# A change to a kernel

A Trainium2 kernel in raw Bass. Each change is traced through the code before it is run; then its result is given, and at the end why.

## The inputs

From the reference program:

~~~python
kernel_name = 'mk_conv_attn_hybrid_d2_conv_nhwc256_r4_6891e7'
~~~

The reference program's inputs, by name, type and shape:

~~~text
x: float32 [32, 16, 16, 64]
L0_conv_w_q: float32 [1, 1, 64, 256]
L0_conv_w_k: float32 [1, 1, 64, 256]
L0_conv_w_v: float32 [1, 1, 64, 256]
L0_conv_w_local: float32 [3, 3, 256, 256]
L0_conv_b_local: float32 [256]
L0_conv_w_out: float32 [1, 1, 256, 64]
L0_conv_b_out: float32 [64]
L1_attn_gamma: float32 [64]
L1_attn_beta: float32 [64]
L1_attn_Wq: float32 [64, 256]
L1_attn_Wk: float32 [64, 256]
L1_attn_Wv: float32 [64, 256]
L1_attn_Wg: float32 [64, 256]
L1_attn_bg: float32 [256]
L1_attn_Wo: float32 [256, 64]
L1_attn_bo: float32 [64]
L1_ffn_router_w: float32 [8, 64]
L1_ffn_w1: float32 [8, 682, 64]
L1_ffn_w2: float32 [8, 64, 682]
L1_ffn_w3: float32 [8, 682, 64]
~~~

## The kernel

This version passes the check below. Parts that the changes do not touch are left out, as marked.

~~~python
from contextlib import ExitStack
import concourse.bass as bass
from concourse import mybir
F32 = mybir.dt.float32
F32R = mybir.dt.float32r
ALU = mybir.AluOpType
ACT = mybir.ActivationFunctionType
AX = mybir.AxisListType
P = 128
BATCH, SIDE, C = 32, 16, 64
L = SIDE * SIDE
TOK = BATCH * L
# ... lines 13 to 19 left out
class Steps:
    def __init__(self, engine, sem, per=0):
        self.engine, self.sem, self.per = engine, sem, per
        self.base, self.n = 0, 0
    def round(self, i):
        assert self.per == 0 or self.n in (0, self.per), (self.n, self.per)
        self.base, self.n = i * self.per, 0
# ... lines 27 to 29 left out
    def settle(self):
        self.engine.wait_ge(self.sem, self.base + self.n)
    def then(self, ins):
        self.did(ins)
        self.settle()
class Shared:
    pass
def allocate(nc, ctx):
    def sb(name, shape, dt=F32):
        return ctx.enter_context(nc.sbuf_tensor(name, shape, dt))
    s = Shared()
    s.ident = sb("ident", [P, P])
    s.x1 = sb("residual", [P, TILES, C])
    s.mean_of_group = sb("mean_of_group", [P, P])
    s.fold = sb("fold", [P, C])
    return s
def constants(nc, s, sem):
    done, filled = sem("constants_done"), sem("constants_filled")
    with nc.Block() as block:
        @block.gpsimd
        def _(eng):
            eng.memset(s.ident[:, :], 0.0).then_inc(filled, 1)
            eng.wait_ge(filled, 1)
            eng.affine_select(out=s.ident[:, :], in_=s.ident[:, :], compare_op=ALU.not_equal, fill=1.0,
                              base=0, pattern=[[-1, P]], channel_multiplier=1).then_inc(done, 1)
            eng.memset(s.mean_of_group[:, :], 1.0 / (2 * L)).then_inc(done, 1)
            eng.memset(s.fold[:, :], 0.0).then_inc(filled, 1)
            for half in range(2):
                eng.wait_ge(filled, 2 + half)
                eng.affine_select(out=s.fold[:, :], in_=s.fold[:, :], compare_op=ALU.not_equal, fill=1.0,
                                  base=-half * C, pattern=[[-1, C]], channel_multiplier=1).then_inc(filled, 1)
            eng.wait_ge(filled, 4)
            eng.wait_ge(done, 2)
def conv_weights(nc, ctx, s, a, sem):
    def sb(name, shape, dt=F32):
        return ctx.enter_context(nc.sbuf_tensor(name, shape, dt))
    s.score_w = sb("score_w", [P, 2, 2, C])
    s.value_w = sb("value_w", [P, 2, 2, 2, C])
    s.tap_w = sb("tap_w", [P, TAPS, 2, C], F32R)
    s.conv_bias = sb("conv_bias", [P, 1])
    with ExitStack() as own:
        def tmp(name, shape, dt=F32):
            return own.enter_context(nc.sbuf_tensor(name, shape, dt))
# ... lines 73 to 88 left out
        with nc.Block() as block:
# ... lines 90 to 157 left out
            def _(eng):
# ... lines 159 to 164 left out
                eng.tensor_tensor(s.conv_bias[0:C, :], psB[0:C, 1, 256:257], b_out[:, :], ALU.add).then_inc(dve_did, 1)
# ... lines 166 to 169 left out
def group_norm(nc, s, sem):
    with ExitStack() as own:
        def tmp(name, shape, dt=F32):
            return own.enter_context(nc.sbuf_tensor(name, shape, dt))
# ... lines 174 to 187 left out
        def spread(t):
            return t[:, :, :].unsqueeze(3).to_broadcast([P, BATCH, groups, 2])
        with nc.Block() as block:
            @block.tensor
            def _(eng):
                eng.wait_ge(x_in, 16 * 2 * WIN)
                for k, t in enumerate((x, sq)):
                    for q in range(PARTS):
                        if k == 1:
                            eng.wait_ge(squares, 1)
                        for h in range(2):
                            first = 2 * q * per + h
                            last = eng.matmul(ps[:, k, q, :], s.mean_of_group[:, :], t[:, first:2 * (q + 1) * per:2, :],
# ... lines 201 to 209 left out
            def _(eng):
                mine = Steps(eng, dve_did)
                for q in range(PARTS):
                    eng.wait_ge(sums, q + 1)
                    mine.did(eng.tensor_reduce(mean[:, q * per:(q + 1) * per, :],
                                               ps[:, 0, q, :].rearrange("p (b g e) -> p b g e", g=groups, e=2), AX.X, ALU.add))
# ... lines 216 to 219 left out
                for q in range(PARTS):
                    eng.wait_ge(sums, PARTS + q + 1)
                    mine.did(eng.tensor_reduce(var[:, q * per:(q + 1) * per, :],
                                               ps[:, 1, q, :].rearrange("p (b g e) -> p b g e", g=groups, e=2), AX.X, ALU.add))
                mine.settle()
                eng.tensor_scalar(var[:, :, :], var[:, :, :], 1e-5, None, ALU.add).then_inc(var_ready, 1)
# ... lines 226 to 228 left out
                for h in range(2):
                    eng.tensor_tensor(half(s.xn, h), half(x, h), spread(rstd), ALU.mult).then_inc(normed, 1)
def newton(eng, mine, y, v, t):
    mine.then(eng.tensor_tensor(t, y, y, ALU.mult))
    mine.then(eng.tensor_tensor(t, t, v, ALU.mult))
    mine.then(eng.tensor_scalar(t, t, -0.5, 1.5, ALU.mult, ALU.add))
    mine.then(eng.tensor_tensor(y, y, t, ALU.mult))
def conv_attention(nc, s, a, sem):
    with ExitStack() as own:
        def tmp(name, shape, dt=F32):
            return own.enter_context(nc.sbuf_tensor(name, shape, dt))
# ... lines 240 to 273 left out
        def there(n):
            return sym(n) or 0 <= n < BATCH
        def rows(half):
            return slice(half * C, (half + 1) * C)
        with nc.Block() as block:
            @block.sync
            def _(eng):
# ... lines 281 to 283 left out
                def stage(n, par):
                    wait(eng, turned_n, n - 1)
                    eng.dma_start(staged[par][:, :, :], s.xn[:, bass.ds(2 * n, 2), :]).then_inc(staged_n[par], 16)
# ... lines 287 to 293 left out
            def _(eng):
# ... lines 295 to 302 left out
                def padded(n, par):
                    eng.wait_ge(xw_n, n + 1)
                    wait(eng, conv_n, n - 1)
                    for t in range(2):
                        eng.tensor_tensor(interior(par, t), squares(par, t),
                                          one[:, 0:1].unsqueeze(2).unsqueeze(3).to_broadcast([P, WIN, 2, WIN]), ALU.mult).then_inc(hi_n, 1)
# ... lines 309 to 312 left out
                def normalize(n, e):
# ... lines 314 to 316 left out
                    eng.tensor_tensor(probs[e][:, :, :], shifted[e][:, :, :],
                                      rden[e][:, :].unsqueeze(2).to_broadcast([P, HEADS, WTOK]), ALU.mult).then_inc(prob_n, 1)
# ... lines 319 to 410 left out
            def _(eng):
# ... lines 412 to 431 left out
                def evict(n):
                    eng.wait_ge(o_n, n + 1)
                    eng.activation(s.conv[:, bass.ds(n * L, L)], ps_c[:, 0:L], ACT.Identity, bias=s.conv_bias[:, 0:1]).then_inc(evict_n, 1)
# ... lines 435 to 454 left out
            def _(eng):
# ... lines 456 to 465 left out
                def maximum(n, e):
                    eng.wait_ge(s_n, n + 1)
                    eng.tensor_reduce(mx[e][:, :], scores(e), AX.X, ALU.max).then_inc(max_n, 1)
                def shift(n, e):
                    eng.wait_ge(max_n, 2 * n + e + 1)
                    wait(eng, prob_n, 2 * n + e - 1)
                    eng.tensor_tensor(shifted[e][:, :, :], scores(e),
                                      mx[e][:, :].unsqueeze(2).to_broadcast([P, HEADS, WTOK]), ALU.subtract).then_inc(sub_n, 1)
                def sums(n, e):
                    eng.wait_ge(exp_n, 2 * n + e + 1)
                    eng.tensor_reduce(den[e][:, :], shifted[e][:, :, :], AX.X, ALU.add).then_inc(den_n, 1)
# ... lines 477 to 495 left out
def axial_weights(nc, s, a, sem):
    with ExitStack() as own:
        def tmp(name, shape, dt=F32):
            return own.enter_context(nc.sbuf_tensor(name, shape, dt))
        raw = tmp("proj_raw", [P, 4, HC])
        loads, kept, scaled, split_n = sem("proj_loads"), sem("kept_loads"), sem("proj_scaled"), sem("proj_split")
        with nc.Block() as block:
# ... lines 503 to 520 left out
            def _(eng):
                eng.wait_ge(loads, 16 * 8)
                eng.tensor_scalar(raw[:, 0, :], raw[:, 0, :], D ** -0.5 * L ** -0.5, None, ALU.mult).then_inc(scaled, 1)
# ... lines 524 to 532 left out
def sym(n):
    return not isinstance(n, int)
def wait(eng, semaphore, n):
    if sym(n) or n > 0:
        eng.wait_ge(semaphore, n)
# ... lines 538 to 543 left out
def ln_center(eng, mine, b, center_n):
    mine.then(eng.tensor_reduce(b.sum[:, :], b.x[:, :, :], AX.X, ALU.add))
    mine.then(eng.tensor_scalar(b.sum[:, :], b.sum[:, :], 1.0 / C, None, ALU.mult))
    eng.tensor_tensor(b.xc[:, :, :], b.x[:, :, :], b.sum[:, :].unsqueeze(2).to_broadcast([P, PAIR, C]), ALU.subtract).then_inc(center_n, 1)
def ln_variance(eng, mine, b, sq_n, sq_wait, var_n):
    eng.wait_ge(sq_n, sq_wait)
    mine.then(eng.tensor_reduce(b.var[:, :], b.sq[:, :, :], AX.X, ALU.add))
    eps = 1e-5
    eng.tensor_scalar(b.var[:, :], b.var[:, :], (1 + eps) / C, eps * eps, ALU.mult, ALU.add).then_inc(var_n, 1)
def ln_scale(eng, mine, b, roots_n, root_wait, center_n):
# ... lines 554 to 557 left out
    mine.then(eng.tensor_tensor(b.xc[:, :, :], b.xc[:, :, :], b.rstd[:, :].unsqueeze(2).to_broadcast([P, PAIR, C]), ALU.mult))
# ... lines 559 to 566 left out
def axial_scores(nc, s, sem):
    with ExitStack() as own:
        def tmp(name, shape, dt=F32):
            return own.enter_context(nc.sbuf_tensor(name, shape, dt))
# ... lines 571 to 598 left out
        with nc.Block() as block:
            @block.gpsimd
            def _(eng):
# ... lines 602 to 605 left out
                def keep(m):
                    eng.wait_ge(res_n, m + 1)
                    eng.tensor_copy(s.x1[:, bass.ds(m * PAIR, PAIR), :], b.x[:, :, :]).then_inc(kept_n, 1)
                def body(m, par, half, norms, projects):
                    if norms:
                        wait(eng, f_n, m - 1)
                        eng.tensor_copy(staged[par][:, :, :], by_position[:, bass.ds(4 * PAIR * m, 4 * PAIR), :]).then_inc(staged_n, 1)
                    if projects:
                        keep(m - 1)
# ... lines 615 to 631 left out
            def _(eng):
# ... lines 633 to 648 left out
                def project(g):
# ... lines 650 to 652 left out
                    for m in range(4):
                        for k in range(2):
                            last = eng.matmul(ps_qk[m][:, :], s.proj[k][:, m // 2, (m % 2) * P:(m % 2 + 1) * P],
                                              s.xt[:, bass.ds(g * GTOK, GTOK)], start=(k == 0), stop=(k == 1))
# ... lines 657 to 665 left out
                def body(m, par, half, norms, projects):
# ... lines 667 to 671 left out
                    if sym(m) or m >= 3:
# ... lines 673 to 684 left out
            def _(eng):
# ... lines 686 to 691 left out
                def body(m, par, half, norms, projects):
                    if projects:
                        for j in range(2):
                            eng.wait_ge(x_n, 2 * m - 1 + j)
                            eng.activation(s.xt[:, bass.ds((2 * m - 2 + j) * GTOK, GTOK)], ps_x[j][:, :], ACT.Copy).then_inc(xt_n, 1)
# ... lines 697 to 714 left out
            def _(eng):
# ... lines 716 to 721 left out
                def body(m, par, half, norms, projects):
# ... lines 723 to 725 left out
                    if norms:
# ... lines 727 to 729 left out
                        eng.tensor_tensor(b.x[:, :, :], s.x1[:, bass.ds(m * PAIR, PAIR), :],
                                          ps_f[:, :].rearrange("p (t c) -> p t c", t=PAIR), ALU.add).then_inc(res_n, 1)
# ... lines 732 to 742 left out
                    if norms:
                        mine.then(eng.tensor_tensor(b.xc[:, :, :], b.xc[:, :, :], s.gamma[:, :].unsqueeze(1).to_broadcast(wide), ALU.mult))
                        eng.tensor_tensor(b.xc[:, :, :], b.xc[:, :, :], s.beta[:, :].unsqueeze(1).to_broadcast(wide), ALU.add).then_inc(z_n, 1)
# ... lines 746 to 757 left out
                mine.then(eng.tensor_reduce(top[:, :], att[:, :, :], AX.X, ALU.max))
                eng.tensor_tensor(att[:, :, :], att[:, :, :], top[:, :].unsqueeze(2).to_broadcast([P, 2, BATCH]), ALU.subtract).then_inc(top_n, 1)
                eng.wait_ge(exp_n, 1)
                mine.then(eng.tensor_reduce(den[:, :], att[:, :, :], AX.X, ALU.add))
                mine.then(eng.reciprocal(top[:, :], den[:, :]))
                mine.then(eng.tensor_tensor(att[:, :, :], att[:, :, :], top[:, :].unsqueeze(2).to_broadcast([P, 2, BATCH]), ALU.mult))
# ... lines 764 to 769 left out
def axial_values(nc, s, sem):
    with ExitStack() as own:
        def tmp(name, shape, dt=F32):
            return own.enter_context(nc.sbuf_tensor(name, shape, dt))
# ... lines 774 to 792 left out
        with nc.Block() as block:
            @block.gpsimd
            def _(eng):
                def body(g, par):
                    wait(eng, g_n, 2 * (g - par))
                    eng.tensor_copy(xs[par][:, :], s.xt[:, bass.ds(g * GTOK, GTOK)].bitcast(F32)).then_inc(xs_n, 1)
                by_groups(eng, body)
            @block.tensor
            def _(eng):
# ... lines 802 to 840 left out
                def body(m, par, this, before):
                    if this:
                        values(m, par)
                    if before:
# ... lines 845 to 848 left out
                    if before:
# ... lines 850 to 852 left out
            def _(eng):
                def body(g, par, this, before):
# ... lines 855 to 867 left out
            def _(eng):
                def body(g, par, this, before):
# ... lines 870 to 875 left out
                    if before:
                        for m in range(2):
                            eng.wait_ge(t_n, 2 * g + m - 1)
                            eng.wait_ge(g_c, 2 * g + m - 1)
                            eng.tensor_tensor(og[1 - par][:, m, :], ps_t[m][:, :], gate[1 - par][:, m, :], ALU.mult).then_inc(og_n, 1)
                        eng.wait_ge(r_n, g)
                        wait(eng, res_n, g - 1)
                        eng.tensor_tensor(biased[:, :, :], ps_r[:, 0:GROUP * C].rearrange("p (t c) -> p t c", c=C),
                                          s.bo[:, :].unsqueeze(1).to_broadcast([P, GROUP, C]), ALU.add).then_inc(biased_n, 1)
                        eng.wait_ge(biased_n, g)
                        tiles = s.x1[:, bass.ds((g - 1) * GROUP, GROUP), :]
                        eng.tensor_tensor(tiles, tiles, biased[:, :, :], ALU.add).then_inc(res_n, 1)
                rounds(eng, body)
EXPERTS, HID = 8, 682
HCHUNK, HCHUNKS = 114, 6
HPAD = HCHUNK * HCHUNKS
PAIRS_OF_CHUNKS = HCHUNKS // 2
SLOT = 512
FTILES = 2 * TOK // SLOT + EXPERTS - 1
SLOTS = FTILES * SLOT
EXPERT_ROWS = TOK // SLOT
R = SLOT // P
ROW = C + 2
def expert_weights(nc, s, a, sem):
    with ExitStack() as own:
        def tmp(name, shape, dt=F32):
            return own.enter_context(nc.sbuf_tensor(name, shape, dt))
        w13 = [tmp(f"w13_in{i}", [HCHUNK, HCHUNKS, 2, C]) for i in range(2)]
# ... lines 904 to 909 left out
        HALF = HCHUNKS // 2
        with nc.Block() as block:
            @block.gpsimd
            def _(eng):
                for i in range(2):
                    eng.memset(w13[i][:, HCHUNKS - 1], 0.0).then_inc(zeroed, 1)
                    eng.memset(w2[i][:, HID:HPAD], 0.0).then_inc(zeroed, 1)
                for t in range(TILES):
                    for k in range(2):
                        eng.indirect_dma_start(s.slot_x[:, :], bass.IndirectOffsetOnAxis(s.slot[k][:, t:t + 1], 0),
# ... lines 920 to 922 left out
            def _(eng):
                eng.wait_ge(zeroed, 4)
                whole = (HCHUNKS - 1) * HCHUNK
                for e in range(EXPERTS):
# ... lines 927 to 929 left out
                    for m, name in enumerate(("w1", "w3")):
                        w = a[f"L1_ffn_{name}"][e]
                        eng.dma_start(w13[i][:, 0:HCHUNKS - 1, m, :], w[0:whole, :].rearrange("(k p) c -> p k c", p=HCHUNK)).then_inc(in_n[i], 16)
                        eng.dma_start(w13[i][0:HID - whole, HCHUNKS - 1, m, :], w[whole:HID, :]).then_inc(in_n[i], 16)
                    eng.dma_start(w2[i][:, 0:HID], a["L1_ffn_w2"][e]).then_inc(in_n[i], 16)
            @block.tensor
            def _(eng):
                for e in range(EXPERTS):
# ... lines 938 to 948 left out
                    for k in range(HCHUNKS):
# ... lines 950 to 952 left out
            def _(eng):
                for e in range(EXPERTS):
# ... lines 955 to 958 left out
                    eng.activation(s.w2[:, e, :, :], ps_2[i][0:HCHUNK, 0:HCHUNKS * C].rearrange("p (k c) -> p k c", c=C),
                                   ACT.Copy).then_inc(w2_n, 1)
            @block.vector
            def _(eng):
                for e in range(EXPERTS):
                    eng.wait_ge(turned, 3 * e + 2)
                    eng.tensor_copy(s.w13[:, e, HALF * HCHUNK:HPAD], ps[1][e % 2][:, 0:HALF * HCHUNK]).then_inc(second_n, 1)
def route(nc, s, a, sem):
    with ExitStack() as own:
        def tmp(name, shape, dt=F32):
            return own.enter_context(nc.sbuf_tensor(name, shape, dt))
        mean, var, rstd, root = (tmp(f"rt_{n}", [P, TILES]) for n in ("mean", "var", "rstd", "root_of_var"))
        sq = [tmp(f"rt_sq{i}", [P, QTILES, C]) for i in range(2)]
        hl = [tmp(f"rt_hl{i}", [P, QTILES, P]) for i in range(2)]
        xt = [tmp(f"rt_xt{i}", [P, GTOK]) for i in range(2)]
        probs, work = tmp("rt_probs", [P, TILES, EXPERTS]), tmp("rt_work", [P, TILES, EXPERTS])
        pick = [tmp(f"rt_pick{k}", [P, TILES, EXPERTS]) for k in range(2)]
        number = tmp("rt_number", [P, EXPERTS])
        best = [tmp(f"rt_best{k}", [P, TILES]) for k in range(2)]
        small = tmp("rt_small", [P, TILES])
        before, ones = tmp("rt_before", [P, P]), tmp("rt_ones", [P, P])
        total, ahead = tmp("rt_total", [P, EXPERTS, TILES]), tmp("rt_ahead", [P, EXPERTS, TILES])
        one_row = tmp("rt_one_row", [P, TILES])
        step = tmp("rt_step", [P, EXPERT_ROWS])
        over = tmp("rt_over", [P, EXPERTS, EXPERT_ROWS])
        count, end, start = tmp("rt_count", [P, EXPERTS]), tmp("rt_end", [P, EXPERTS]), tmp("rt_start", [P, EXPERTS])
        slot_f = tmp("rt_slot_f", [P, TILES])
# ... lines 986 to 991 stand in the diff
        center_n, sq_n, var_n, root_n, z_n, hi_n, lo_n, x_n, xt_n, l_n, twin_n = (
            sem(f"rt_{n}") for n in ("center", "sq", "var", "root", "z", "hi", "lo", "x", "xt", "logit", "second_rows"))
        const_n, max_n, exp_n, picked_n, ranked_n, slots_n, zero_n = (
            sem(f"rt_{n}") for n in ("const", "max", "exp", "picked", "ranked", "slots", "zero_slots"))
        rw_n = sem("rt_router_loads")
        filled_n, ids_n = sem("rt_filled"), sem("rt_ids")
        blank = tmp("rt_blank", [P, R, ROW])
        def quarter(q):
            return slice(q * QTILES, (q + 1) * QTILES)
        with nc.Block() as block:
            @block.sync
            def _(eng):
                for half in range(2):
                    eng.dma_start(s.router[half * C:(half + 1) * C, :], a["L1_ffn_router_w"].rearrange("e c -> c e"),
                                  allow_slow_non_contiguous=True).then_inc(rw_n, 16)
                eng.wait_ge(filled_n, 2)
                eng.dma_start(s.slot_x[:, :].rearrange("(k p r) c -> p k (r c)", p=P, r=R),
                              blank[:, :, :].rearrange("p r c -> p (r c)").unsqueeze(1).to_broadcast([P, FTILES, R * ROW])).then_inc(zero_n, 16)
# ... lines 1010 to 1012 left out
                eng.dma_start(s.summed[TOK:TOK + SLOT, :].rearrange("(p r) c -> p r c", p=P), blank[:, :, 0:C]).then_inc(zero_n, 16)
                eng.wait_ge(zero_n, 16 * 6)
            @block.gpsimd
            def _(eng):
                eng.memset(blank[:, :, :], 0.0).then_inc(filled_n, 1)
                eng.wait_ge(filled_n, 1)
                for q in range(4):
                    wait(eng, ids_n, q)
                    eng.iota(s.rows[0][q * BATCH:(q + 1) * BATCH, :, C + 1].bitcast(mybir.dt.int32), pattern=[[4, TILES]], base=q,
                             channel_multiplier=L).then_inc(ids_n, 1)
                eng.wait_ge(ids_n, 4)
                eng.tensor_copy(s.rows[1][:, :, C + 1].bitcast(mybir.dt.int32), s.rows[0][:, :, C + 1].bitcast(mybir.dt.int32)).then_inc(ids_n, 1)
                eng.wait_ge(filled_n, 1)
                eng.iota(blank[:, :, C + 1].bitcast(mybir.dt.int32), pattern=[[1, R]], base=TOK, channel_multiplier=R).then_inc(filled_n, 1)
                eng.memset(ones[:, :], 1.0).then_inc(const_n, 1)
                eng.memset(one_row[:, :], 1.0).then_inc(const_n, 1)
# ... lines 1029 to 1038 stand in the diff
                def logits(g):
                    eng.wait_ge(xt_n, g + 1)
                    for t in range(GROUP):
                        tile = g * GROUP + t
                        last = eng.matmul(ps_l[:, tile * EXPERTS:(tile + 1) * EXPERTS], xt[g % 2][:, t * P:(t + 1) * P], s.router[:, :],
                                          start=True, stop=True)
                    last.then_inc(l_n, 1)
                for g in range(GROUPS):
                    q, place = divmod(g, QTILES // GROUP)
                    if place == 0:
                        eng.wait_ge(hi_n, q + 1)
                        eng.wait_ge(lo_n, q + 1)
                    wait(eng, xt_n, g - 1)
                    for t in range(GROUP):
                        last = eng.transpose(ps_x[g % 2][:, t * P:(t + 1) * P], hl[q % 2][:, place * GROUP + t, :], s.ident[:, :])
                    last.then_inc(x_n, 1)
# ... lines 1055 to 1060 left out
                eng.matmul(ps_p[:, :], before[:, :], chosen, start=True, stop=True)
                eng.matmul(ps_c[:, :], ones[:, :], chosen, start=True, stop=True).then_inc(ranked_n, 1)
            @block.scalar
            def _(eng):
                def square(q):
                    wait(eng, var_n, q - 1)
                    eng.wait_ge(center_n, q + 1)
                    eng.activation(sq[q % 2][:, :, :], s.rows[0][:, quarter(q), 0:C], ACT.Square).then_inc(sq_n, 1)
# ... lines 1069 to 1075 left out
                for q in range(QUARTERS):
# ... lines 1077 to 1079 left out
                    eng.activation(root[:, quarter(q)], var[:, quarter(q)], ACT.Sqrt).then_inc(root_n, 1)
# ... lines 1081 to 1086 left out
                    eng.activation(hl[q % 2][:, :, 0:C].bitcast(F32R), s.rows[0][:, quarter(q), 0:C], ACT.Copy).then_inc(hi_n, 1)
                    eng.activation(s.rows[1][:, quarter(q), 0:C], s.rows[0][:, quarter(q), 0:C], ACT.Copy).then_inc(twin_n, 1)
# ... lines 1089 to 1097 left out
            def _(eng):
                mine = Steps(eng, sem("rt_norm_dve"))
                def over_channels(t, q):
                    return t[:, quarter(q)].unsqueeze(2).to_broadcast([P, QTILES, C])
                def center(q):
                    x, m = s.x1[:, quarter(q), :], mean[:, quarter(q)]
                    mine.then(eng.tensor_reduce(m, x, AX.X, ALU.add))
                    mine.then(eng.tensor_scalar(m, m, 1.0 / C, None, ALU.mult))
                    eng.tensor_tensor(s.rows[0][:, quarter(q), 0:C], x, over_channels(mean, q), ALU.subtract).then_inc(center_n, 1)
                center(0)
                center(1)
                for q in range(QUARTERS):
                    v, r, t = var[:, quarter(q)], rstd[:, quarter(q)], root[:, quarter(q)]
                    eng.wait_ge(sq_n, q + 1)
                    mine.then(eng.tensor_reduce(v, sq[q % 2][:, :, :], AX.X, ALU.add))
                    eng.tensor_scalar(v, v, 1.0 / C, 1e-5, ALU.mult, ALU.add).then_inc(var_n, 1)
# ... lines 1114 to 1118 left out
                    eng.tensor_tensor(s.rows[0][:, quarter(q), 0:C], s.rows[0][:, quarter(q), 0:C], over_channels(rstd, q),
                                      ALU.mult).then_inc(z_n, 1)
                    eng.wait_ge(hi_n, q + 1)
                    eng.tensor_tensor(hl[q % 2][:, :, C:2 * C], s.rows[0][:, quarter(q), 0:C], hl[q % 2][:, :, 0:C],
                                      ALU.subtract).then_inc(lo_n, 1)
                logits = ps_l[:, :].rearrange("p (t e) -> p t e", e=EXPERTS)
                wide = [P, TILES, EXPERTS]
                mine = Steps(eng, sem("rt_pick_dve"))
                def over_experts(t):
                    return t[:, :].unsqueeze(2).to_broadcast(wide)
                def over_tokens(t):
                    return t[:, :].unsqueeze(1).to_broadcast(wide)
                eng.wait_ge(l_n, GROUPS)
                eng.wait_ge(const_n, 6)
                mine.then(eng.tensor_reduce(small[:, :], logits, AX.X, ALU.max))
                eng.tensor_tensor(work[:, :, :], logits, over_experts(small), ALU.subtract).then_inc(max_n, 1)
                eng.wait_ge(exp_n, 1)
                mine.then(eng.tensor_reduce(small[:, :], work[:, :, :], AX.X, ALU.add))
                mine.then(eng.reciprocal(small[:, :], small[:, :]))
                mine.then(eng.tensor_tensor(probs[:, :, :], work[:, :, :], over_experts(small), ALU.mult))
                for k in range(2):
                    mine.then(eng.tensor_reduce(best[k][:, :], probs[:, :, :], AX.X, ALU.max))
                    mine.then(eng.tensor_tensor(work[:, :, :], probs[:, :, :], over_experts(best[k]), ALU.is_lt))
                    mine.then(eng.tensor_scalar(work[:, :, :], work[:, :, :], float(EXPERTS), None, ALU.mult))
                    mine.then(eng.tensor_tensor(work[:, :, :], work[:, :, :], over_tokens(number), ALU.add))
                    mine.then(eng.tensor_reduce(small[:, :], work[:, :, :], AX.X, ALU.min))
                    mine.then(eng.tensor_tensor(pick[k][:, :, :], over_tokens(number), over_experts(small), ALU.is_equal))
                    if k == 0:
                        mine.then(eng.tensor_scalar(work[:, :, :], pick[0][:, :, :], 2.0, None, ALU.mult))
                        mine.then(eng.tensor_tensor(probs[:, :, :], probs[:, :, :], work[:, :, :], ALU.subtract))
                eng.tensor_tensor(work[:, :, :], pick[0][:, :, :], pick[1][:, :, :], ALU.add).then_inc(picked_n, 1)
                mine.then(eng.tensor_tensor(small[:, :], best[0][:, :], best[1][:, :], ALU.add))
                mine.then(eng.tensor_scalar(small[:, :], small[:, :], 1e-9, None, ALU.add))
                mine.then(eng.reciprocal(small[:, :], small[:, :]))
                for k in range(2):
                    mine.did(eng.tensor_tensor(s.rows[k][:, :, C], best[k][:, :], small[:, :], ALU.mult))
                eng.wait_ge(ranked_n, 1)
                mine.then(eng.tensor_copy(total[:, :, :], ps_c[:, :].rearrange("p (t e) -> p e t", e=EXPERTS)))
                for e in range(EXPERTS):
                    mine.did(eng.tensor_tensor_scan(ahead[:, e, :], one_row[:, :], total[:, e, :], 0.0, ALU.mult, ALU.add))
                mine.settle()
                mine.then(eng.tensor_tensor(over[:, :, :], ahead[:, :, TILES - 1:TILES].to_broadcast([P, EXPERTS, EXPERT_ROWS]),
                                            step[:, :].unsqueeze(1).to_broadcast([P, EXPERTS, EXPERT_ROWS]), ALU.is_gt))
                mine.then(eng.tensor_reduce(count[:, :], over[:, :, :], AX.X, ALU.add))
                mine.then(eng.tensor_tensor_scan(end[:, :], one_row[:, 0:EXPERTS], count[:, :], 0.0, ALU.mult, ALU.add))
                mine.then(eng.tensor_tensor(start[:, :], end[:, :], count[:, :], ALU.subtract))
                mine.then(eng.tensor_scalar(start[:, :], start[:, :], float(SLOT), None, ALU.mult))
                mine.then(eng.tensor_tensor(ahead[:, :, :], ahead[:, :, :], total[:, :, :], ALU.subtract))
                mine.then(eng.tensor_tensor(ahead[:, :, :], ahead[:, :, :], start[:, :].unsqueeze(2).to_broadcast([P, EXPERTS, TILES]), ALU.add))
                mine.then(eng.tensor_tensor(probs[:, :, :], ps_p[:, :].rearrange("p (t e) -> p t e", e=EXPERTS),
                                            ahead[:, :, :].rearrange("p e t -> p t e"), ALU.add))
                for k in range(2):
                    mine.then(eng.tensor_tensor(work[:, :, :], probs[:, :, :], pick[k][:, :, :], ALU.mult))
                    mine.then(eng.tensor_reduce(slot_f[:, :], work[:, :, :], AX.X, ALU.add))
                    eng.tensor_copy(s.slot[k][:, :], slot_f[:, :]).then_inc(slots_n, 1)
                    eng.wait_ge(slots_n, k + 1)
                mine.then(eng.tensor_tensor(past[:, :, :], tile_no[:, :].unsqueeze(2).to_broadcast([P, FTILES, EXPERTS]),
                                            end[:, :].unsqueeze(1).to_broadcast([P, FTILES, EXPERTS]), ALU.is_ge))
# ... lines 1177 to 1182 stand in the diff
            return own.enter_context(nc.sbuf_tensor(name, shape, dt))
        I32, U32 = mybir.dt.int32, mybir.dt.uint32
        x = [tmp(f"ex_x{i}", [P, R, C + ROW]) for i in range(4)]
        gate = [tmp(f"ex_gate{i}", [P, R]) for i in range(4)]
        number = [tmp(f"ex_number{i}", [P, R], I32) for i in range(4)]
        xt = [tmp(f"ex_xt{i}", [P, SLOT]) for i in range(2)]
        w13 = [tmp(f"ex_w13_{i}", [P, HPAD]) for i in range(2)]
        w2 = [tmp(f"ex_w2_{i}", [HCHUNK, HCHUNKS, C]) for i in range(2)]
        act = [tmp(f"ex_act{i}", [HCHUNK, SLOT]) for i in range(2)]
        h = [tmp(f"ex_h{i}", [HCHUNK, HCHUNKS, SLOT]) for i in range(2)]
        y = tmp("ex_y", [P, SLOT])
        paced = tmp("ex_paced_by", [P, 2])
        out = [tmp(f"ex_out{i}", [P, R, C]) for i in range(2)]
        def bank(name):
            return own.enter_context(nc.psum_tensor(name, [P, 512], F32))
        ps_x, ps_o = bank("ex_ps_x"), bank("ex_ps_o")
        ps_y, ps_1, ps_3 = ([bank(f"ex_ps_{n}{i}") for i in range(2)] for n in "y13")
# ... lines 1200 to 1206 stand in the diff
        def run(eng, body, rounds=ROUNDS):
            for k in range(4):
                body(k, k, 0)
            with eng.Fori(1, rounds + 1) as i:
                for u in range(4):
                    body(4 * i + u, u, i)
            for k in range(4 + 4 * rounds, FTILES):
                body(k, k % 4, k // 4)
        def after(k, n):
# ... lines 1216 to 1221 stand in the diff
            @block.sync
            def _(eng):
                def load(k, buf):
                    rows = slot_x[bass.ds(k, 1)].rearrange("o p r c -> (o p) r c")
                    eng.dma_start(x[buf][:, :, C:C + ROW], rows).then_inc(x_in[buf], 16)
                    eng.dma_start(x[buf][:, :, 0:C], rows[:, :, 0:C]).then_inc(x_in[buf], 16)
                def body(k, buf, quarter):
                    if sym(k) or k + 4 <= LAST:
                        eng.wait_ge(gate_n, k + 1)
                        eng.wait_ge(x_n, k + 1)
                        load(k + 4, buf)
                for k in range(4):
                    load(k, k)
                run(eng, body, ROUNDS - 1)
            @block.gpsimd
# ... lines 1237 to 1260 stand in the diff
                    eng.wait_ge(x_in[buf], 32 * (quarter + 1))
                    wait(eng, xt_n, k)
                    for r in range(R):
                        last = eng.transpose(ps_x[:, r * P:(r + 1) * P], x[buf][:, r, 0:2 * C], s.ident[:, :])
                    last.then_inc(x_n, 1)
                def hidden(k, par, c):
                    if c == 0:
                        eng.wait_ge(xt_n, k + 1)
                        eng.wait_ge(w13_n, k + 1)
                    wait(eng, act_n, HCHUNKS * k + c - 1)
                    wait(eng, h_n, HCHUNKS * k + c - 1)
                    for i, (ps, done) in enumerate(((ps_1, h1_n), (ps_3, h3_n))):
                        eng.matmul(ps[c % 2][0:HCHUNK, :], w13[par][half(i), c * HCHUNK:(c + 1) * HCHUNK], xt[par][half(i), :],
                                   start=True, stop=True).then_inc(done, 1)
                def product(k, par):
                    eng.wait_ge(w2_n, k + 1)
                    wait(eng, yc_n, k - 1)
                    for pair in range(PAIRS_OF_CHUNKS):
                        eng.wait_ge(h_n, HCHUNKS * k + 2 * pair + 2)
# ... lines 1280 to 1284 left out
                def turn_out(k):
                    eng.wait_ge(yc_n, k + 1)
                    wait(eng, oc_n, k)
                    for r in range(R):
                        last = eng.matmul(ps_o[:, r * C:(r + 1) * C], y[:, r * P:(r + 1) * P], s.fold[:, :], start=True, stop=True)
                    last.then_inc(o_n, 1)
                def body(k, buf, quarter):
                    par = buf % 2
                    for c in range(HCHUNKS):
                        hidden(k, par, c)
                        if c == 1 and after(k, 1):
                            product(k - 1, 1 - par)
                        if c == 2:
                            if after(k, 2):
                                turn_out(k - 2)
                            if before_last(k):
                                turn_in(k + 1, (buf + 1) % 4, quarter + (buf + 1) // 4)
                turn_in(0, 0, 0)
                run(eng, body)
                turn_out(LAST - 1)
                product(LAST, LAST % 2)
                turn_out(LAST)
            @block.scalar
            def _(eng):
# ... lines 1309 to 1311 left out
                def weights(k, par):
                    e = eng.value_load(s.owner[0:1, bass.ds(k, 1)], min_val=0, max_val=EXPERTS - 1)
                    eng.activation(w2[par][:, :, :], s.w2[:, bass.ds(e, 1)].rearrange("p o k c -> p (o k) c"),
# ... lines 1315 to 1319 left out
                def body(k, buf, quarter):
                    par = buf % 2
                    for c in range(HCHUNKS):
                        eng.wait_ge(h1_n, HCHUNKS * k + c + 1)
                        wait(eng, h_n, HCHUNKS * k + c - 1)
                        eng.activation(act[c % 2][:, :], ps_1[c % 2][0:HCHUNK, :], ACT.Silu).then_inc(act_n, 1)
                        if c == 1:
                            weights(k, par)
                        if c == 2:
                            if after(k, 1):
                                copy_y(k - 1, 1 - par)
                            if before_last(k):
                                across(k + 1, 1 - par)
                across(0, 0)
                run(eng, body)
                copy_y(LAST, LAST % 2)
            @block.vector
            def _(eng):
                def weights(k, par):
                    e = eng.value_load(s.owner[0:1, bass.ds(k, 1)], min_val=0, max_val=EXPERTS - 1)
# ... lines 1340 to 1352 stand in the diff
                    par = buf % 2
                    for c in range(HCHUNKS):
                        eng.wait_ge(act_n, HCHUNKS * k + c + 1)
                        eng.wait_ge(h3_n, HCHUNKS * k + c + 1)
                        if c == 0:
                            wait(eng, y_n, k - 1)
# ... lines 1359 to 1373 stand in the diff
        @block.sync
        def _(eng):
            eng.dma_start(out.rearrange("b r c e -> (b r c) e"), s.summed[0:TOK, :]).then_inc(copied, 16)
            eng.wait_ge(copied, 16)
def hybrid_block(nc, a, out):
    with ExitStack() as ctx:
        def sem(name):
            return ctx.enter_context(nc.semaphore(name))
        s = allocate(nc, ctx)
        constants(nc, s, sem)
        with ExitStack() as upto_layer2:
            def sb(name, shape, dt=F32):
                return upto_layer2.enter_context(nc.sbuf_tensor(name, shape, dt))
            s.conv = sb("conv_out", [P, TOK])
            with ExitStack() as layer1:
                s.xn = layer1.enter_context(nc.sbuf_tensor("gn_xn", [P, TILES, C], F32))
                s.gn_x, s.gn_x_in = layer1.enter_context(nc.sbuf_tensor("gn_x", [P, TILES, C], F32)), sem("gn_x_in")
                s.x1_in = sem("residual_in")
                conv_weights(nc, layer1, s, a, sem)
                group_norm(nc, s, sem)
                conv_attention(nc, s, a, sem)
            s.xt = sb("norm_T", [P, TOK], F32R)
            s.proj = [sb(f"proj{k}", [P, 4, HC], F32R) for k in range(2)]
            s.wo, s.bo, s.bg = sb("wo_sb", [P, 2, C]), sb("bo_sb", [P, C]), sb("bg_sb", [P, 2])
            s.gamma, s.beta = sb("gamma_sb", [P, C]), sb("beta_sb", [P, C])
            s.att_w = sb("att_w", [P, HEADS, P])
            axial_weights(nc, s, a, sem)
            axial_scores(nc, s, sem)
            axial_values(nc, s, sem)
        def sb(name, shape, dt=F32):
# ... lines 1404 to 1409 stand in the diff
        s.slot_x = nc.dram_tensor("slot_x", [SLOTS, ROW], F32, kind="Internal").ap()
        s.summed = nc.dram_tensor("summed", [TOK + SLOT, C], F32, kind="Internal").ap()
        with ExitStack() as dispatch:
            s.rows = [dispatch.enter_context(nc.sbuf_tensor(f"rows{k}", [P, TILES, ROW], F32)) for k in range(2)]
            route(nc, s, a, sem)
            expert_weights(nc, s, a, sem)
        experts(nc, s, sem)
        finish(nc, s, out, sem)
_INS = ['x', 'L0_conv_w_q', 'L0_conv_w_k', 'L0_conv_w_v', 'L0_conv_w_local', 'L0_conv_b_local', 'L0_conv_w_out',
        'L0_conv_b_out', 'L1_attn_gamma', 'L1_attn_beta', 'L1_attn_Wq', 'L1_attn_Wk', 'L1_attn_Wv', 'L1_attn_Wg',
        'L1_attn_bg', 'L1_attn_Wo', 'L1_attn_bo', 'L1_ffn_router_w', 'L1_ffn_w1', 'L1_ffn_w2', 'L1_ffn_w3']
_OUTS = [((BATCH, SIDE, SIDE, C), 'float32')]
def kernel(**inputs):
    import numpy as _np
    import concourse.bacc as _bacc
    from concourse import mybir as _mybir
# ... lines 1426 to 1437 left out
~~~

## The check

Each version is built for the chip and then run in the instruction-level simulator with its race detector on. The run must end, and the outputs must be finite and agree with the reference within bounds. A version can fail by a data race, a semaphore race, a deadlock, NaN or inf, wrong values, a read of memory that it has not written, or a refusal by the build. The simulator fills memory that was never written with NaN and refuses most reads of bytes that still belong to an earlier tile.

## Change 1, to the kernel above

~~~diff
--- before.py
+++ after.py
@@ -986,6 +986,8 @@
         tile_no = tmp("rt_tile_no", [P, FTILES])
         past = tmp("rt_past", [P, FTILES, EXPERTS])
         owner = tmp("rt_owner", [P, FTILES])
+        first = tmp("rt_first_of_owner", [P, FTILES])
+        adds = tmp("rt_adds_before", [P, 1 + FTILES + 1])
         def bank(name):
             return own.enter_context(nc.psum_tensor(name, [P, 512], F32))
         ps_x, ps_l, ps_p, ps_c = [bank(f"rt_ps_x{i}") for i in range(2)], bank("rt_ps_l"), bank("rt_ps_p"), bank("rt_ps_c")
@@ -1029,10 +1031,13 @@
                 eng.wait_ge(const_n, 2)
                 eng.affine_select(out=before[:, :], in_=ones[:, :], compare_op=ALU.is_gt, fill=0.0, base=0,
                                   pattern=[[1, P]], channel_multiplier=-1).then_inc(const_n, 1)
+                eng.iota(adds[:, 1:1 + FTILES + 1], pattern=[[16 * R, (FTILES + 1) // 4], [0, 4]], base=0, channel_multiplier=0,
+                         allow_small_or_imprecise_dtypes=True).then_inc(ids_n, 1)
+                eng.memset(adds[:, 0:1], 0.0).then_inc(ids_n, 1)
                 for t, n, by in ((number, EXPERTS, 1), (step, EXPERT_ROWS, SLOT), (tile_no, FTILES, 1)):
                     eng.iota(t[:, :], pattern=[[by, n]], base=0, channel_multiplier=0,
                              allow_small_or_imprecise_dtypes=True).then_inc(const_n, 1)
-                eng.wait_ge(ids_n, 5)
+                eng.wait_ge(ids_n, 7)
             @block.tensor
             def _(eng):
                 eng.wait_ge(rw_n, 32)
@@ -1177,6 +1182,16 @@
                 mine.then(eng.tensor_reduce(owner[:, :], past[:, :, :], AX.X, ALU.add))
                 mine.then(eng.tensor_scalar(owner[:, :], owner[:, :], float(EXPERTS - 1), None, ALU.min))
                 mine.then(eng.tensor_copy(s.owner[:, :], owner[:, :]))
+                mine.then(eng.tensor_tensor(past[:, :, :], past[:, :, :], count[:, :].unsqueeze(1).to_broadcast([P, FTILES, EXPERTS]), ALU.mult))
+                mine.then(eng.tensor_reduce(first[:, :], past[:, :, :], AX.X, ALU.add))
+                mine.then(eng.tensor_tensor(first[:, :], first[:, :], tile_no[:, :], ALU.is_equal))
+                mine.then(eng.tensor_tensor(owner[:, :], tile_no[:, :], end[:, EXPERTS - 1:EXPERTS].to_broadcast([P, FTILES]), ALU.is_ge))
+                mine.then(eng.tensor_tensor(first[:, :], first[:, :], owner[:, :], ALU.max))
+                mine.then(eng.tensor_scalar(first[:, :], first[:, :], 16.0 * R, None, ALU.mult))
+                eng.wait_ge(ids_n, 7)
+                mine.then(eng.tensor_tensor(first[:, :], first[:, :], adds[:, 0:FTILES], ALU.add))
+                mine.then(eng.tensor_scalar(first[:, :], first[:, :], 16.0 * R, None, ALU.max))
+                mine.then(eng.tensor_copy(s.adds_before[:, :], first[:, :]))
 def experts(nc, s, sem):
     with ExitStack() as own:
         def tmp(name, shape, dt=F32):
@@ -1200,7 +1215,7 @@
         x_in = [sem(f"ex_x_in{i}") for i in range(4)]
         gate_n, x_n, xt_n, w13_n, w2_n, h1_n, h3_n, act_n, h_n, y_n, yc_n, o_n, oc_n = (
             sem(f"ex_{n}") for n in ("gate", "x", "xt", "w13", "w2", "h1", "h3", "act", "h", "y", "y_copied", "o", "o_copied"))
-        added, paced_n = sem("ex_added"), sem("ex_paced")
+        added, paced_n = [sem(f"ex_added{i}") for i in range(4)], sem("ex_paced")
         slot_x = s.slot_x[:, :].rearrange("(k p r) c -> k p r c", p=P, r=R)
         LAST = FTILES - 1
         ROUNDS = (FTILES - 4 - 1) // 4
@@ -1216,6 +1231,8 @@
             return sym(k) or k >= n
         def before_last(k):
             return sym(k) or k < LAST
+        def adds(n):
+            return 16 * R * n
         def half(i):
             return slice(i * C, (i + 1) * C)
         with nc.Block() as block:
@@ -1237,24 +1254,27 @@
             def _(eng):
                 eng.memset(paced[:, :], 1.0).then_inc(paced_n, 1)
                 eng.wait_ge(paced_n, 1)
-                def wait_result(k):
-                    wait(eng, added, 16 * R * k)
+                def wait_result(k, buf):
+                    if sym(k) or k > 0:
+                        before = eng.value_load(s.adds_before[0:1, bass.ds(k, 1)], min_val=adds(1), max_val=adds(FTILES))
+                        eng.wait_ge(added[(buf - 1) % 4], before)
                     eng.wait_ge(paced_n, k + 1)
                     eng.wait_ge(oc_n, k + 1)
                     eng.tensor_tensor(paced[:, 1:2], paced[:, 0:1], paced[:, 0:1], ALU.mult).then_inc(paced_n, 1)
                 def scatter(k, buf):
                     for j in range(R):
                         eng.indirect_dma_start(s.summed[:, :], bass.IndirectOffsetOnAxis(number[buf][:, j:j + 1].bitcast(U32), 0),
-                                               out[buf % 2][:, j, :], None, compute_op=ALU.add).then_inc(added, 16)
+                                               out[buf % 2][:, j, :], None, compute_op=ALU.add).then_inc(added[buf], 16)
                 def body(k, buf, quarter):
                     if after(k, 2):
-                        wait_result(k - 2)
+                        wait_result(k - 2, (buf - 2) % 4)
                         scatter(k - 2, (buf - 2) % 4)
                 run(eng, body)
                 for k in (LAST - 1, LAST):
-                    wait_result(k)
+                    wait_result(k, k % 4)
                     scatter(k, k % 4)
-                eng.wait_ge(added, 16 * R * FTILES)
+                for i in range(4):
+                    eng.wait_ge(added[i], adds(len(range(i, FTILES, 4))))
             @block.tensor
             def _(eng):
                 def turn_in(k, buf, quarter):
@@ -1340,13 +1360,15 @@
                     eng.tensor_scalar(w13[par][:, :], s.w13[:, bass.ds(e, 1), :].rearrange("p o n -> p (o n)"),
                                       1.0, None, ALU.mult).then_inc(w13_n, 1)
                 def keep(k, buf, quarter):
-                    wait(eng, added, 16 * R * (k - 3))
+                    if after(k, 4):
+                        eng.wait_ge(added[buf], adds(quarter))
                     eng.wait_ge(x_in[buf], 32 * (quarter + 1))
                     eng.tensor_copy(gate[buf][:, :], x[buf][:, :, 2 * C])
                     eng.tensor_copy(number[buf][:, :], x[buf][:, :, 2 * C + 1].bitcast(I32)).then_inc(gate_n, 1)
-                def result(k, buf):
+                def result(k, buf, adds_done):
                     eng.wait_ge(o_n, k + 1)
-                    wait(eng, added, 16 * R * (k - 1))
+                    if after(k, 2):
+                        eng.wait_ge(added[(buf - 2) % 4], adds_done)
                     eng.tensor_tensor(out[buf % 2][:, :, :], ps_o[:, 0:R * C].rearrange("p (r c) -> p r c", c=C),
                                       gate[buf][:, :].unsqueeze(2).to_broadcast([P, R, C]), ALU.mult).then_inc(oc_n, 1)
                 def body(k, buf, quarter):
@@ -1359,15 +1381,14 @@
                         eng.tensor_tensor(h[par][:, c, :], act[c % 2][:, :], ps_3[c % 2][0:HCHUNK, :], ALU.mult).then_inc(h_n, 1)
                         if c == 1 and before_last(k):
                             weights(k + 1, 1 - par)
-                        if c == 2 and before_last(k):
-                            keep(k + 1, (buf + 1) % 4, quarter + (buf + 1) // 4)
+                        if c == HCHUNKS - 1:
+                            keep(k, buf, quarter)
                         if c == 3 and after(k, 2):
-                            result(k - 2, (buf - 2) % 4)
+                            result(k - 2, (buf - 2) % 4, adds(quarter))
                 weights(0, 0)
-                keep(0, 0, 0)
                 run(eng, body)
-                result(LAST - 1, (LAST - 1) % 4)
-                result(LAST, LAST % 4)
+                for k in (LAST - 1, LAST):
+                    result(k, k % 4, adds((k - 2) // 4 + 1))
 def finish(nc, s, out, sem):
     copied = sem("output_copied")
     with nc.Block() as block:
@@ -1404,6 +1425,7 @@
             return ctx.enter_context(nc.sbuf_tensor(name, shape, dt))
         s.slot = [sb(f"slot{k}", [P, TILES], mybir.dt.uint32) for k in range(2)]
         s.owner = sb("owner", [P, FTILES], mybir.dt.int32)
+        s.adds_before = sb("adds_before", [P, FTILES], mybir.dt.int32)
         s.router = sb("router", [P, EXPERTS])
         s.w13 = sb("w13", [P, EXPERTS, HPAD])
         s.w2 = sb("w2_sb", [HCHUNK, EXPERTS, HCHUNKS, C])
~~~

### Trace

1. The diff, hunk by hunk.
 - Route allocations: `first` [P,39] and `adds` [P,41], F32 (FTILES = 32 + 7 = 39).
 - Route gpsimd: an iota and a memset into `adds`, each raising `ids_n`; the last wait goes from 5 to 7.
 - Route vector: nine settled operations after the `s.owner` copy and a wait on `ids_n`, ending in `s.adds_before`.
 - Experts: `added` becomes four semaphores, chosen by tile mod 4; helper `adds(n)` = 64n, since R = 4.
 - Experts gpsimd: `wait_result` waits for a loaded number on `added[(buf - 1) % 4]`; scatters raise `added[buf]`; four closing waits.
 - Experts vector: new thresholds in `keep` and `result`; `keep` moves from tile k+1 at c == 2 to tile k at c == 5.
 - `s.adds_before` [P,39] int32, allocated in the outer context.

2. Shapes of the table. The iota pattern is [[64, 10], [0, 4]], because (39+1)//4 = 10. It yields 40 numbers, and `adds[:, 1:41]` has 40 elements. So adds[k] = 64*((k-1)//4) for k ≥ 1, and adds[0] = 0 from the memset. `adds[:, 0:FTILES]` reads columns 0 to 38, all written. The Vector read comes after `eng.wait_ge(ids_n, 7)`. The increments are 4 (row iotas), 1 (tensor_copy), 1 (iota), 1 (memset), so 7 is the full count and no subset can meet it. Pool waits for nothing from Vector in that block, so no cycle arises.

3. What does `first` hold? `past[k,e]` is 1 where k ≥ end[e]. Times `count` and summed, it gives the start tile of k's owner. Example counts 5, 0, 4: ends 5, 5, 9. At k = 5 the sum is 5+0 = 5, equal to tile_no, so the tile is first. At k = 6 the sum is 5, so it is not. Empty experts add zero. Beyond end[7], the `is_ge` against `end[:, EXPERTS - 1:EXPERTS]` sets the flag for every tile. `owner` is overwritten only after the settled copy to `s.owner`. Each of the chain's operations is settled by `mine.then`, so no same-engine read is stale. All operands are SBUF tiles starting at partition 0, and the int32 output is a conversion like that of `s.owner`.

4. The number per tile is max(64, 64*first + 64*((k-1)//4)). For a first tile it is 64*((k-1)//4 + 1), exactly the total on `added[(k-1)%4]` once scatter k-1 has landed. For other tiles with k ≥ 5 it demands only scatter k-5. The largest is 64*(37//4 + 1) = 640, inside `max_val` = 2496; the smallest is 64 = `min_val`. Tile 0 skips the wait.

5. Are two scatters into `s.summed` allowed in flight together? The Trainium skill's DMA page warns that an accumulate concurrent with another on the same bytes loses an addition, so rows must be disjoint. For non-first k, tile k-1 belongs to the same expert. A token's two picks are different experts, so it appears once per expert. Padding rows TOK+p*R+r stand only in an expert's last tile and in the tiles past the end. A non-first tile's predecessor is full, and tiles past the end all wait. So tiles k-1 and k share no row.

6. For a first tile, is waiting on scatter k-1's semaphore enough for k-2 and older? Scatter k also needs `oc_n` ≥ k+1, hence result(k). Result(k) waits on `added[(buf - 2) % 4]` for scatter k-2, and result(k-1) did so for k-3. All tiles up to k-2 have landed before scatter k, with the first-tile wait adding k-1. The suspicion closes.

7. Thresholds in `result`. Loop trip k = 4, buf 0, quarter 1: result(2, 2, 64) waits `added[0]` ≥ 64, scatter 0. Middle trip k = 21, buf 1, quarter 5: result(19, 3, 320) waits `added[1]` ≥ 320, scatters 1, 5, 9, 13, 17, five of them. End: result(37) waits on `added[3]` for 64*(35//4+1) = 576, nine scatters 3 to 35. Result(38) waits on `added[0]` for 640, ten scatters 0 to 36. The closing waits give 10, 10, 10, 9 tiles, total 39.

8. Semaphore sharing. One `added[i]` is raised by four DMAs of one tile, and waits take multiples of 64. Can a later tile's increments fill an earlier tile's count? Scatter k+4 on the same semaphore needs result(k+4), which comes after result(k+2) waited for scatter k in full. So two tiles never overlap on one semaphore. For k ≥ 5 the non-first Pool wait has its threshold reached by k-5 before k-1 was issued, for the same reason. No ambiguity remains.

9. `keep(k)` at c == 5. It waits `added[buf]` ≥ 64*quarter: at k = 21 that is scatter 17 = k-4, the last reader of `number[buf]`. Gate's earlier reader, result(k-4), ran in body k-2. `x_in[buf]` ≥ 32*(quarter+1) is the load for tile k; the next load into that buffer waits `gate_n` ≥ k+1, so it cannot mix.

10. Deadlock through the later `keep`? Load(k+4) is now freed at the end of body k. Turn_in(k+4) runs in body k+3, so PE needs only a Vector body three earlier. Keep(k) needs scatter k-4, which needs result(k-4) in body k-2 and at most scatter k-5. All dependencies point backward. Pool in body 6 waits only on results 4 and earlier. No cycle.

11. Is the gate read ordered after its write, now that they are closer? `eng.tensor_copy(gate[buf]...)` has no increment, and the skill's Vector page says that same-engine read-after-write needs a semaphore. For k ≤ 37, the next body's `h_n` increments follow the copy; ScalarE waits on them before `act_n`, which Vector waits on before result(k). For k = 38 no further body exists. Vector issues keep(38), result(37), result(38). Result(38) waits `o_n` ≥ 39; turn_out(38) waits `oc_n` ≥ 38, met only by result(37), which is behind the copies. So the chain keep(38) → result(37) → `oc_n` → `o_n` → result(38) holds. Scatter 38 reads `number[2]` after `oc_n` ≥ 39.

12. Pool operands. `value_load` reads `s.adds_before[0:1, ...]` in SBUF, written in route's block and settled. The index k-2 is at least 2 in the loop and reaches 33. `wait_ge` already takes loop expressions; a loaded number is a runtime value of the kind that `value_load` gives for indexing. The unseen part is whether the builder takes it as a threshold and the two-dimensional iota over a flat output.

13. Three more semaphores are added and under 500 bytes per partition; the semaphore total cannot be formed because declarations are left out.

14. Weighing. Counts, orders and disjointness all close. The riskiest access is the overlapping accumulate of tiles k-1 and k, closed by the `first` flag together with result's wait on scatter k-2. Remaining doubt lies in the loaded threshold and the iota pattern, neither shown to fail. The forecast is a pass.

Verdict before the run: it passes the check (chance of passing: 85 in 100).

### Result

The version passed the check. It also gave the right result on a Trainium2 chip.

## Why change 1 passed

A near version failed with a semaphore race:

~~~text
SemaphoreRace: Pool (I-4313) waits for semaphore $235 ex_added >= 1, which can be met by Pool (I-4292) (incremented it to 16) and also by Pool (I-4301) (incremented it to 64): on hardware the wait may pass after either.
~~~

From that version to this one (the hunks that bear on the fault; 3 others are left out):

~~~diff
--- before.py
+++ after.py
@@ -1031,8 +1032,11 @@
                 eng.affine_select(out=before[:, :], in_=ones[:, :], compare_op=ALU.is_gt, fill=0.0, base=0,
                                   pattern=[[1, P]], channel_multiplier=-1).then_inc(const_n, 1)
+                eng.iota(adds[:, 1:1 + FTILES + 1], pattern=[[16 * R, (FTILES + 1) // 4], [0, 4]], base=0, channel_multiplier=0,
+                         allow_small_or_imprecise_dtypes=True).then_inc(ids_n, 1)
+                eng.memset(adds[:, 0:1], 0.0).then_inc(ids_n, 1)
                 for t, n, by in ((number, EXPERTS, 1), (step, EXPERT_ROWS, SLOT), (tile_no, FTILES, 1)):
                     eng.iota(t[:, :], pattern=[[by, n]], base=0, channel_multiplier=0,
                              allow_small_or_imprecise_dtypes=True).then_inc(const_n, 1)
-                eng.wait_ge(ids_n, 5)
+                eng.wait_ge(ids_n, 7)
             @block.tensor
             def _(eng):
@@ -1180,7 +1184,13 @@
                 mine.then(eng.tensor_copy(s.owner[:, :], owner[:, :]))
                 mine.then(eng.tensor_tensor(past[:, :, :], past[:, :, :], count[:, :].unsqueeze(1).to_broadcast([P, FTILES, EXPERTS]), ALU.mult))
-                mine.then(eng.tensor_reduce(others[:, :], past[:, :, :], AX.X, ALU.add))
-                mine.then(eng.tensor_scalar(others[:, :], others[:, :], 16.0 * R, 1.0, ALU.mult, ALU.max))
-                mine.then(eng.tensor_copy(s.others[:, :], others[:, :]))
+                mine.then(eng.tensor_reduce(first[:, :], past[:, :, :], AX.X, ALU.add))
+                mine.then(eng.tensor_tensor(first[:, :], first[:, :], tile_no[:, :], ALU.is_equal))
+                mine.then(eng.tensor_tensor(owner[:, :], tile_no[:, :], end[:, EXPERTS - 1:EXPERTS].to_broadcast([P, FTILES]), ALU.is_ge))
+                mine.then(eng.tensor_tensor(first[:, :], first[:, :], owner[:, :], ALU.max))
+                mine.then(eng.tensor_scalar(first[:, :], first[:, :], 16.0 * R, None, ALU.mult))
+                eng.wait_ge(ids_n, 7)
+                mine.then(eng.tensor_tensor(first[:, :], first[:, :], adds[:, 0:FTILES], ALU.add))
+                mine.then(eng.tensor_scalar(first[:, :], first[:, :], 16.0 * R, None, ALU.max))
+                mine.then(eng.tensor_copy(s.adds_before[:, :], first[:, :]))
 def experts(nc, s, sem):
     with ExitStack() as own:
@@ -1206,5 +1216,5 @@
         gate_n, x_n, xt_n, w13_n, w2_n, h1_n, h3_n, act_n, h_n, y_n, yc_n, o_n, oc_n = (
             sem(f"ex_{n}") for n in ("gate", "x", "xt", "w13", "w2", "h1", "h3", "act", "h", "y", "y_copied", "o", "o_copied"))
-        added, paced_n = sem("ex_added"), sem("ex_paced")
+        added, paced_n = [sem(f"ex_added{i}") for i in range(4)], sem("ex_paced")
         slot_x = s.slot_x[:, :].rearrange("(k p r) c -> k p r c", p=P, r=R)
         LAST = FTILES - 1
@@ -1243,8 +1255,8 @@
                 eng.memset(paced[:, :], 1.0).then_inc(paced_n, 1)
                 eng.wait_ge(paced_n, 1)
-                def wait_result(k):
+                def wait_result(k, buf):
                     if sym(k) or k > 0:
-                        earlier = eng.value_load(s.others[0:1, bass.ds(k, 1)], min_val=1, max_val=16 * R * FTILES)
-                        eng.wait_ge(added, earlier)
+                        before = eng.value_load(s.adds_before[0:1, bass.ds(k, 1)], min_val=adds(1), max_val=adds(FTILES))
+                        eng.wait_ge(added[(buf - 1) % 4], before)
                     eng.wait_ge(paced_n, k + 1)
                     eng.wait_ge(oc_n, k + 1)
@@ -1253,14 +1265,15 @@
                     for j in range(R):
                         eng.indirect_dma_start(s.summed[:, :], bass.IndirectOffsetOnAxis(number[buf][:, j:j + 1].bitcast(U32), 0),
-                                               out[buf % 2][:, j, :], None, compute_op=ALU.add).then_inc(added, 16)
+                                               out[buf % 2][:, j, :], None, compute_op=ALU.add).then_inc(added[buf], 16)
                 def body(k, buf, quarter):
                     if after(k, 2):
-                        wait_result(k - 2)
+                        wait_result(k - 2, (buf - 2) % 4)
                         scatter(k - 2, (buf - 2) % 4)
                 run(eng, body)
                 for k in (LAST - 1, LAST):
-                    wait_result(k)
+                    wait_result(k, k % 4)
                     scatter(k, k % 4)
-                eng.wait_ge(added, 16 * R * FTILES)
+                for i in range(4):
+                    eng.wait_ge(added[i], adds(len(range(i, FTILES, 4))))
             @block.tensor
             def _(eng):
@@ -1348,11 +1361,13 @@
                                       1.0, None, ALU.mult).then_inc(w13_n, 1)
                 def keep(k, buf, quarter):
-                    wait(eng, added, 16 * R * (k - 3))
+                    if after(k, 4):
+                        eng.wait_ge(added[buf], adds(quarter))
                     eng.wait_ge(x_in[buf], 32 * (quarter + 1))
                     eng.tensor_copy(gate[buf][:, :], x[buf][:, :, 2 * C])
                     eng.tensor_copy(number[buf][:, :], x[buf][:, :, 2 * C + 1].bitcast(I32)).then_inc(gate_n, 1)
-                def result(k, buf):
+                def result(k, buf, adds_done):
                     eng.wait_ge(o_n, k + 1)
-                    wait(eng, added, 16 * R * (k - 1))
+                    if after(k, 2):
+                        eng.wait_ge(added[(buf - 2) % 4], adds_done)
                     eng.tensor_tensor(out[buf % 2][:, :, :], ps_o[:, 0:R * C].rearrange("p (r c) -> p r c", c=C),
                                       gate[buf][:, :].unsqueeze(2).to_broadcast([P, R, C]), ALU.mult).then_inc(oc_n, 1)
@@ -1370,9 +1385,9 @@
                             keep(k, buf, quarter)
                         if c == 3 and after(k, 2):
-                            result(k - 2, (buf - 2) % 4)
+                            result(k - 2, (buf - 2) % 4, adds(quarter))
                 weights(0, 0)
                 run(eng, body)
-                result(LAST - 1, (LAST - 1) % 4)
-                result(LAST, LAST % 4)
+                for k in (LAST - 1, LAST):
+                    result(k, k % 4, adds((k - 2) // 4 + 1))
 def finish(nc, s, out, sem):
     copied = sem("output_copied")
~~~

The weakest place is Pool's wait before `scatter(k)`, since successive scatters may now overlap. A tile raises its semaphore by four DMAs of 16. The near version kept one `added` and floored its loaded threshold at 1 (`16.0 * R, 1.0, ALU.mult, ALU.max`). The message shows `ex_added >= 1` met by I-4292 (to 16) or by I-4301 (to 64): likely the first and fourth DMAs of tile 0, at Pool's wait for tile 1.

Here `first[:, :], 16.0 * R, None, ALU.max` raises the floor to 64, the sum of all four, so no subset meets it. `added[buf]` also splits tiles by k mod 4. Overlapping tiles k-1 and k therefore count apart, and `eng.wait_ge(added[(buf - 2) % 4], adds_done)` orders tile k+4 after scatter k. Each threshold is a full multiple of 64 on its own semaphore.

The sums stay right because `first` makes an expert's first tile, and every tile past the end, wait for scatter k-1; other neighbours share no row. The deciding rule, one semaphore per in-flight slot and only the full count meaning landed, is in the Trainium skill's DMA page; the message states the ambiguity. A version with only the floor changed, or only the semaphores split, was not run.

The trace in hindsight. The forecast was right. Steps 4 and 8 decided it: the smallest threshold is 64, and two tiles on one semaphore do not overlap. Steps 5 and 6 close the lost-addition risk. Recounted: 39 tiles, 40 iota elements, `ids_n` 7, thresholds 320, 576 and 640, closing tiles 10, 10, 10, 9, and 156 + 164 + 156 = 476 bytes. Step 12 left open whether the builder takes a loaded threshold and the two-dimensional iota; the pass settles both, and the near message shows a wait on `ex_added >= 1`, so a loaded threshold was already accepted there. Step 13 left the semaphore total open because declarations are left out; it fits, as the build passed.

To carry over. When scatters are allowed to overlap, check that every wait, a loaded threshold's floor included, asks for the full sum of all DMAs of a tile, and that tiles in flight together raise different semaphores, or that each increment a wait does not count is ordered after that wait or after the increments it counts. Check separately that overlapping accumulates touch disjoint rows.
